# A change to a kernel

A Trainium2 kernel in raw Bass. Each change is traced through the code before it is run; then its result is given, and at the end why.

## The inputs

The reference program's inputs, by name, type and shape:

~~~text
L0_attn_hidden_states: float32 [8, 512, 128]
L0_attn_ln1_g: float32 [128]
L0_attn_ln1_b: float32 [128]
L0_attn_ln2_g: float32 [128]
L0_attn_ln2_b: float32 [128]
L0_attn_q_U: float32 [128, 16, 48]
L0_attn_q_V: float32 [16, 48, 8]
L0_attn_q_b: float32 [16, 8]
L0_attn_k_U: float32 [128, 16, 48]
L0_attn_k_V: float32 [16, 48, 8]
L0_attn_k_b: float32 [16, 8]
L0_attn_v_U: float32 [128, 16, 48]
L0_attn_v_V: float32 [16, 48, 8]
L0_attn_v_b: float32 [16, 8]
L0_attn_out_U: float32 [128, 96]
L0_attn_out_V: float32 [96, 128]
L0_attn_out_b: float32 [128]
L0_attn_fc1_U: float32 [128, 64]
L0_attn_fc1_V: float32 [64, 512]
L0_attn_fc1_b: float32 [512]
L0_attn_fc2_U: float32 [512, 64]
L0_attn_fc2_V: float32 [64, 128]
L0_attn_fc2_b: float32 [128]
L0_ffn_norm_weight: float32 [128]
L0_ffn_router_w: float32 [8, 128]
L0_ffn_sw1: float32 [128, 512]
L0_ffn_sb1: float32 [512]
L0_ffn_sw2: float32 [512, 128]
L0_ffn_sb2: float32 [128]
L0_ffn_ew1: float32 [8, 128, 512]
L0_ffn_eb1: float32 [8, 512]
L0_ffn_ew2: float32 [8, 512, 128]
L0_ffn_eb2: float32 [8, 128]
L0_c: float32 [8, 128]
L0_wmod: float32 [128, 768]
~~~

## The kernel

This version passes the check below. Parts that the changes do not touch are left out, as marked.

~~~python
import math
import struct
from contextlib import ExitStack
import concourse.bass as bass
from concourse import mybir
F32 = mybir.dt.float32
BF16 = mybir.dt.bfloat16
U32 = mybir.dt.uint32
I32 = mybir.dt.int32
ALU = mybir.AluOpType
ACT = mybir.ActivationFunctionType
AXIS = mybir.AxisListType
P = 128
B, S, D = 8, 512, 128
NT = S // P
# ... lines 16 to 51 left out
T_AT, Q_AT, K_AT, K_OUT_AT, LOAD_AT, V_AT = -9, -9, -8, -7, -6, -3
# ... lines 53 to 57 left out
def batch_at(n, offset):
    b, left = divmod(n - offset, GROUPS)
    return b if left == 0 and 0 <= b < B else None
# ... lines 61 to 88 left out
RING = ring_order()
PLACE = {one: k for k, one in enumerate(RING)}
RING_BANK = [k % 3 if k < len(RING) - 4 else 2 for k in range(len(RING))]
BY_ACT = {one: k for k, one in enumerate(one for one in RING if one[0] in "MTKVQU")}
BY_DVE = {one: k for k, one in enumerate(one for one in RING if one[0] in "OB")}
def layer_order():
# ... lines 95 to 99 left out
    return {one: k for k, one in enumerate(order)}
# ... lines 101 to 123 left out
def wait(eng, sem, value):
    if not isinstance(value, int) or value > 0:
        eng.wait_ge(sem, value)
# ... lines 127 to 148 left out
def adaln_block(nc, a, out):
    ctx = ExitStack()
    with ctx:
# ... lines 152 to 155 left out
        def sem(name):
            return ctx.enter_context(nc.semaphore(name))
# ... lines 158 to 168 left out
        ident = sb("ident", [P, P])
# ... lines 170 to 187 left out
        mod_sb = second.take(B, 2 * D)
        ps_s2 = pb("ps_s2", [P, 4, 512])
# ... lines 190 to 192 left out
        mod_d = dram("mod_d", (B, 6 * D))
# ... lines 194 to 205 left out
        def attend():
# ... lines 207 to 222 left out
            mod = work[0:B, at:at + 6 * D].rearrange("b (k d) -> b k d", d=D)
# ... lines 224 to 235 left out
            qk_f = second.take(2, S)
            qk_rest = second.take(2, S)
            qk_part = second.take(2, 3, S, dt=BF16)
# ... lines 239 to 256 left out
            upper_k = sb("upper_k", [P, P], BF16, until=front)
            probs = work[:].rearrange("p (b n) -> p b n", b=2)
            c_loaded, cols_loaded, pairs_loaded, small_loaded = sem("c_loaded"), sem("cols_loaded"), sem("pairs_loaded"), sem("small_loaded")
# ... lines 260 to 266 stand in the diff
            x_scaled, h_ready, h_stats, h_moments = sem("x_scaled"), sem("h_ready"), sem("h_stats"), sem("h_moments")
            h_eps, h_rstd, xn_ready, h_biased = sem("h_eps"), sem("h_rstd"), sem("xn_ready"), sem("h_biased")
            after_stats, after_moments, after_eps, after_rstd = sem("after_stats"), sem("after_moments"), sem("after_eps"), sem("after_rstd")
            after_ready, after_stored, after_biased = sem("after_ready"), sem("after_stored"), sem("after_biased")
            filled = {u: sem("filled_" + u) for u in ("T", "Q", "K", "V", "M", "O", "U")}
            act_emptied, dve_emptied, zero_rows = sem("act_emptied"), sem("dve_emptied"), sem("zero_rows")
            qk_rest_ready, qk_mid, qk_low = sem("qk_rest_ready"), sem("qk_mid"), sem("qk_low")
            qk_stored, st_loaded = sem("qk_stored"), [sem(f"st_loaded{g}") for g in range(GROUPS)]
            max_split, max_stored, max_loaded = sem("max_split"), sem("max_stored"), [sem("max_loaded0"), sem("max_loaded1")]
            s1_done, max_taken = sem("s1_done"), sem("max_taken")
            s2_done, exp_done, pv_done = sem("s2_done"), sem("exp_done"), sem("pv_done")
            ctx_out, ctx_stored, ctx_loaded, sum_loaded = sem("ctx_out"), [sem("ctx_stored0"), sem("ctx_stored1")], sem("ctx_loaded"), sem("sum_loaded")
# ... lines 279 to 284 stand in the diff
            gate_b, shared_w1, shared_w2 = early.take(B, D), early.take(FF), early.take(NF, D)
            sb2_all, router_t = early.take(D), early.take(E)
            DENSE = 8
# ... lines 288 to 348 left out
            with nc.Block() as block:
                @block.sync
                def _(sp):
# ... lines 352 to 356 left out
                    for k in range(2):
                        sp.dma_start(q_d[k, len(PRODUCTS)].rearrange("p (c s) -> p c s", c=2),
                                     zeros[:].bitcast(BF16).unsqueeze(1).to_broadcast([P, 2, S // 2])).then_inc(zero_rows, 16)
                    sp.dma_start(cols[:], a["cols"]).then_inc(cols_loaded, 16)
                    sp.dma_start(x_sb[:, 2 * NT:3 * NT, :], x_tok[:, 2 * NT:3 * NT, :]).then_inc(x_loaded[1], 16)
                    sp.dma_start(out_b_all, a["out_b"].partition_broadcast(P)).then_inc(small_loaded, 16)
                    sp.dma_start(fc2_bias[:], a["fc2_b"].partition_broadcast(P)).then_inc(small_loaded, 16)
                    for dst, name in ((out_ut, "out_ut"), (out_v, "out_v"), (fc1_ut, "fc1_ut"), (fc1_v, "fc1_v"),
                                      (fc2_ut, "fc2_ut"), (fc2_v, "fc2_v")):
                        sp.dma_start(dst, a[name]).then_inc(small_loaded, 16)
                    sp.wait_ge(mod_copied, 1)
                    sp.wait_ge(mod_ready, 1)
# ... lines 369 to 376 stand in the diff
                            for g in range(GROUPS):
                                wait(sp, st_loaded[g], 64 * (b - 1))
                        dst = (q_d, k_d)[m][b % 2, 0:len(PRODUCTS)].rearrange("k p s -> p k s")
                        part = qk_part[:, m]
# ... lines 381 to 384 left out
                        else:
                            sp.dma_start(dst[:, 0:3], part[:, 0:1].to_broadcast([P, 3, S])).then_inc(qk_stored, 16)
                            sp.dma_start(dst[:, 3:5], part[:, 1:2].to_broadcast([P, 2, S])).then_inc(qk_stored, 16)
# ... lines 388 to 403 left out
                    def store_max(m):
                        wait(sp, act_emptied, BY_ACT["M", m] + 1)
# ... lines 406 to 432 left out
                    def move_rec(b):
# ... lines 434 to 438 left out
                        sp.dma_start(rec_rows[:], rec_d.unsqueeze(1).to_broadcast([HEADS, DH, S])).then_inc(rec_loaded, 16)
                    def step(n):
                        for g, later in ((0, 0), (1, 0), (2, 1), (3, 2)):
                            b = batch_at(n, LOAD_AT + later)
                            if b is not None:
                                load_stack(b, g)
                        if batch_at(n, CTX_AT) is not None:
# ... lines 446 to 448 left out
                        if batch_at(n, K_OUT_AT - 1) is not None:
                            store_stack(batch_at(n, K_OUT_AT - 1), 0)
                        if batch_at(n, K_OUT_AT) is not None:
                            store_stack(batch_at(n, K_OUT_AT), 1)
# ... lines 453 to 456 left out
                        if batch_at(n, CTX_AT) is not None:
                            move_rec(batch_at(n, CTX_AT))
                        if batch_at(n, AFTER_OUT_AT) is not None:
                            b = batch_at(n, AFTER_OUT_AT)
                            sp.wait_ge(act_emptied, BY_ACT["U", b] + 1)
                            wait(sp, after_stored, 16 * b)
                            sp.dma_start(after_d[b], after_t[:]).then_inc(after_stored, 16)
                        if n == EARLY_STEP:
                            sp.wait_ge(h_ready, NT * B)
                            sp.wait_ge(filled["V"], B)
                            sp.wait_ge(qk_low, 2 * B)
                            sp.wait_ge(qk_stored, 16 * 6 * B)
                            sp.wait_ge(mod_stored, 32)
                            sp.wait_ge(after_stored, 16 * DEEP)
                            sp.dma_start(x2_t[:], after_d[0:DEEP].rearrange("b p s -> p b s")).then_inc(x2_loaded[0], 16)
                            for k, at in enumerate((2, 3, 4)):
                                sp.dma_start(gate_rows[:, :, k * D:(k + 1) * D], mod_d[:, at * D:(at + 1) * D].partition_broadcast(P))\
# ... lines 474 to 477 left out
                            sp.dma_start(sb2_all[:], a["sb2"].partition_broadcast(P)).then_inc(dense_loaded, 16)
                            sp.dma_start(gate_b[:], mod_d[:, 5 * D:6 * D].partition_broadcast(P)).then_inc(dense_loaded, 16)
                        if n == MOD_STEP:
                            sp.wait_ge(mod_ready, 4)
                            sp.dma_start(mod_d[:, 2 * D:6 * D], mod[:, 2:6, :].rearrange("b k d -> b (k d)")).then_inc(mod_stored, 16)
# ... lines 483 to 517 left out
                def _(pool):
                    def rstd_of(k, b, moments_ready, eps_added, ready):
                        m = b % 2
                        pool.wait_ge(moments_ready, NT * (b + 1))
                        pool.tensor_tensor(var_eps[:, k, m, :], moments[:, k, m, :, 1], ln_eps[:], ALU.add).then_inc(eps_added, 1)
                        pool.wait_ge(eps_added, b + 1)
                        pool.tensor_tensor(rstd[:, k, m, :], var_eps[:, k, m, :], half_neg[:], ALU.pow).then_inc(ready, 1)
                    def x_rstd_of(b):
                        rstd_of(0, b, x_moments, x_eps, x_rstd)
                    def h_rstd_of(b):
                        rstd_of(1, b, h_moments, h_eps, h_rstd)
# ... lines 529 to 532 left out
                    pool.memset(ident[:], 0.0).then_inc(consts, 1)
                    pool.memset(later_q[:], 0.0).then_inc(consts, 1)
                    pool.memset(ident_h[:], 0.0).then_inc(consts, 1)
                    pool.memset(lower_k[:], 0.0).then_inc(consts, 1)
                    pool.memset(upper_k[:], 0.0).then_inc(consts, 1)
# ... lines 538 to 545 stand in the diff
                                       pattern=[[-1, P]], channel_multiplier=1).then_inc(consts2, 1)
                    for half in range(2):
                        rows = slice(HALF * half, HALF * half + HALF)
                        done = 3 + 3 * half
                        pool.wait_ge(consts2, done)
                        pool.affine_select(out=ident_h[rows], in_=ident_h[rows], compare_op=ALU.not_equal, fill=1.0, base=0,
                                           pattern=[[-1, HALF]], channel_multiplier=1).then_inc(consts2, 1)
                        for k, (tensor, base) in enumerate(((lower_k, 0), (upper_k, HALF))):
                            pool.wait_ge(consts2, done + k + 1)
                            pool.affine_select(out=tensor[rows], in_=tensor[rows], compare_op=ALU.is_ge, fill=MASKED, base=base,
                                               pattern=[[-1, P]], channel_multiplier=1).then_inc(consts2, 1)
                    pool.wait_ge(consts2, 9)
# ... lines 558 to 570 stand in the diff
                        pool.tensor_tensor(qk_part[:, m, 2], qk_rest[:, m], qk_part[:, m, 1], ALU.subtract).then_inc(qk_low, 1)
                    def split_max(m):
                        done = SPLIT_OPS * m
# ... lines 574 to 576 left out
                        pool.tensor_scalar(neg_part[:, 0], taken, -1.0, None, ALU.mult).then_inc(max_split, 1)
                        pool.wait_ge(max_split, done + 1)
                        pool.tensor_tensor(neg_left[:, 0], taken, neg_part[:, 0], ALU.add).then_inc(max_split, 1)
                        pool.wait_ge(max_split, done + 2)
                        pool.tensor_scalar(neg_part[:, 1], neg_left[:, 0], -1.0, None, ALU.mult).then_inc(max_split, 1)
                        pool.wait_ge(max_split, done + 3)
                        pool.tensor_tensor(neg_left[:, 1], neg_left[:, 0], neg_part[:, 1], ALU.add).then_inc(max_split, 1)
                        pool.wait_ge(max_split, done + 4)
                        pool.tensor_scalar(neg_part[:, 2], neg_left[:, 1], -1.0, None, ALU.mult).then_inc(max_split, 1)
                    def step(n):
# ... lines 587 to 595 stand in the diff
                        if batch_at(n, REC_AT) is not None:
                            b_out = batch_at(n, REC_AT)
                            pool.wait_ge(rec_loaded, 16 * (b_out + 1))
                            pool.wait_ge(ctx_loaded, 16 * JH * (b_out + 1))
                            wait(pool, filled["O"], b_out)
                            pool.tensor_tensor(ctx_n[:], ctx_t[:], rec_rows[:], ALU.mult).then_inc(ctx_ready, 1)
                        if b is not None:
                            qk_remainder(b, 1)
                        for offset, of in ((STATS_AT, x_rstd_of), (H_STATS_AT, h_rstd_of)):
                            later = batch_at(n, offset)
                            if later is not None and later >= NORM_EARLY:
                                of(later)
                        if batch_at(n, AFTER_STATS_AT) is not None:
                            after_rstd_of(batch_at(n, AFTER_STATS_AT))
                        b = batch_at(n, AFTER_OUT_AT)
                        if b is not None:
# ... lines 612 to 615 left out
                            pool.tensor_tensor(hh, hh, fc2_bias[:].unsqueeze(1).to_broadcast([P, NT, D]), ALU.add).then_inc(after_biased, 1)
                        b = batch_at(n, 3)
                        if b is not None:
# ... lines 619 to 622 left out
                            pool.tensor_tensor(hh, hh, out_bias[:].unsqueeze(1).to_broadcast([P, NT, D]), ALU.add).then_inc(h_biased, 1)
# ... lines 624 to 627 left out
                    def root_of(b):
                        m = b % 2
                        pool.wait_ge(d_x_moments, (NT + 1) * (b + 1))
                        pool.tensor_tensor(d_var_eps[:, 0, :], d_moments[:, m, :, 1], ln_eps[:], ALU.add).then_inc(d_x_eps, 1)
# ... lines 632 to 634 left out
                        pool.tensor_tensor(shift[:, m, :], neg_mean[:, m, :], d_rstd[:, 0, m, :], ALU.mult).then_inc(x_shift, 1)
                    def rms_of(b):
                        m = b % 2
                        pool.wait_ge(squared, NT * (b + 1))
                        pool.tensor_tensor(mean_sq[:], sum_sq[:, m, :], per_d[:], ALU.mult).then_inc(averaged, 1)
                        pool.wait_ge(averaged, b + 1)
                        pool.tensor_tensor(d_var_eps[:, 1, :], mean_sq[:], rms_eps[:], ALU.add).then_inc(n3_eps, 1)
# ... lines 642 to 687 left out
                def _(act):
# ... lines 689 to 695 left out
                    for stack in q_st:
                        act.activation(stack[:].rearrange("p g j s -> p (g j s)").bitcast(F32), zeros[:, 0:1].to_broadcast([P, GROUPS * JH * S // 2]), ACT.Copy)\
                            .then_inc(q_zeroed, 1)
                    for v in v_sb:
                        act.activation(v[:].rearrange("p i h e -> p (i h e)"),
                                       zeros[:, 0:1].to_broadcast([P, NT * HEADS * 32]), ACT.Copy, bias=1.0).then_inc(v_ones, 1)
                    def exp_unit(n, u):
# ... lines 703 to 710 left out
                        src = ps_s2[:, 2 * (u % 2):2 * (u % 2) + 2, 0:len(js) * length // 2]
                        act.activation(dst, src, ACT.Exp, scale=SCALE).then_inc(exp_done, 1)
                    def empty_t(b):
# ... lines 714 to 717 left out
                        act.activation(x_t[:, b % 2], ring("T", b), ACT.Identity, bias=col("ln1_b"), scale=col("ln1_g")).then_inc(act_emptied, 1)
                    def empty_qk(b, m):
                        act.wait_ge(filled["QK"[m]], b + 1)
                        wait(act, qk_rest_ready, 2 * (b - 1) + m + 1)
                        act.activation(qk_f[:, m], ring("QK"[m], b), ACT.Identity, bias=col("qk"[m] + "_b"))
                        wait(act, qk_stored, 16 * 6 * b)
                        act.activation(qk_part[:, m, 0], ring("QK"[m], b), ACT.Identity, bias=col("qk"[m] + "_b")).then_inc(act_emptied, 1)
                    def qk_middle(b, m):
                        act.wait_ge(qk_rest_ready, 2 * b + m + 1)
                        act.activation(qk_part[:, m, 1], qk_rest[:, m], ACT.Copy).then_inc(qk_mid, 1)
                    def empty_v(b):
                        act.wait_ge(filled["V"], b + 1)
                        wait(act, pv_done, GROUPS * (b - 1))
                        act.activation(v_sb[b % 2][:, :, :, 0:DH].rearrange("p i h e -> p (i h) e"),
                                       ring("V", b).rearrange("p (n e) -> p n e", e=DH), ACT.Copy).then_inc(act_emptied, 1)
                    def empty_max(m):
                        act.wait_ge(filled["M"], m + 1)
                        wait(act, max_stored, 16 * m)
                        act.activation(max_rows[:], ring("M", m)[0:MROWS * JH * NT, 0:P // 2].bitcast(BF16), ACT.Copy).then_inc(act_emptied, 1)
# ... lines 737 to 740 left out
                    def empty_after(b):
                        act.wait_ge(filled["U"], b + 1)
                        wait(act, after_stored, 16 * b)
                        act.activation(after_t[:], ring("U", b), ACT.Identity, bias=col("ln2_b"), scale=col("ln2_g")).then_inc(act_emptied, 1)
                    def step(n):
                        has = 0 <= n < NG
                        if n == 1:
                            act.wait_ge(mod_stored, 32)
                        if has:
                            exp_unit(n, 0)
                        if batch_at(n, AFTER_OUT_AT) is not None:
# ... lines 752 to 757 left out
                        if b is not None:
# ... lines 759 to 764 left out
                        if batch_at(n, T_AT) is not None:
                            empty_t(batch_at(n, T_AT))
                        if b is not None:
                            empty_qk(b, 1)
                        if batch_at(n, V_AT) is not None:
                            empty_v(batch_at(n, V_AT))
                        if batch_at(n, Q_AT) is not None:
# ... lines 772 to 775 left out
                        if b is not None:
# ... lines 777 to 785 left out
                    def gelu(b):
                        wait(act, fc2_done, b)
                        for k in range(NF):
                            act.wait_ge(layer_filled, LAYERS["F", b, k] + 1)
                            act.activation(hidden[:, k, :], ps_s2[:, LAYERS["F", b, k] % 4, :], ACT.Gelu_apprx_tanh,
# ... lines 791 to 803 left out
                    def relu(b):
                        wait(act, l2_done, b)
                        for k in range(NF):
                            act.wait_ge(layer_filled, LAYERS["L", b, k] + 1)
                            act.activation(s_hidden[:, k, :], ps_s2[:, LAYERS["L", b, k] % 4, :], ACT.Relu, bias=col("sb1", k)).then_inc(layer_emptied, 1)
# ... lines 809 to 831 left out
                            act.activation(n3_t[:, S * (n - 1):S * n], ps_s1[:, 0, :], ACT.Copy, scale=col("norm_w")).then_inc(n3t_out, 1)
                @block.tensor
                def _(pe):
# ... lines 835 to 840 stand in the diff
                            for half in range(2):
                                rows = slice(HALF * half, HALF * half + RANK)
                                at = DH * (PAIRS * m + k)
# ... lines 844 to 851 stand in the diff
                        if same:
                            before = RING[same[-1]]
                            if before[0] == "S":
                                pe.wait_ge(max_taken, before[1] + 1)
                            elif before in BY_ACT:
                                pe.wait_ge(act_emptied, BY_ACT[before] + 1)
                            else:
                                pe.wait_ge(dve_emptied, BY_DVE[before] + 1)
                        return ring(name, k)
# ... lines 861 to 866 stand in the diff
                            mm = pe.matmul(ps_s2[:, 3, k * P:(k + 1) * P], fc2_ut[:, k * P:(k + 1) * P], fc2_v, start=True, stop=True)
                        mm.then_inc(small_done, 1)
                    def bias_product():
                        pe.wait_ge(small_copied, 4)
                        pe.matmul(bank("B", 0)[:, 0:D], vb_wide, w_out[:], start=True, stop=True).then_inc(small_done, 1)
                    def transpose_x(b):
                        pe.wait_ge(xn_ready, NT * (b + 1))
                        into = bank("T", b)
                        for i in range(NT):
                            mm = pe.transpose(into[:, i * P:(i + 1) * P], xn[:, b % 2, i, :], ident[:])
                        mm.then_inc(filled["T"], 1)
                    def transpose_after(b):
                        pe.wait_ge(after_ready, NT * (b + 1))
                        into = bank("U", b)
                        for i in range(NT):
                            mm = pe.transpose(into[:, i * P:(i + 1) * P], after_n[:, i, :], ident[:])
                        mm.then_inc(filled["U"], 1)
                    def project(b, m):
                        if b == 0 and m == 0:
                            pe.wait_ge(w_qkv_ready, 6)
                        pe.wait_ge(act_emptied, BY_ACT["T", b] + 1)
                        pe.matmul(bank("QK"[m], b), w_qkv[:, m, :], x_t[:, b % 2], start=True, stop=True).then_inc(filled["QK"[m]], 1)
                    def project_v(b):
                        into = bank("V", b)
                        pe.wait_ge(act_emptied, BY_ACT["T", b] + 1)
# ... lines 892 to 894 left out
                    def s1(m, *units):
# ... lines 896 to 898 left out
                        for u in units:
# ... lines 900 to 906 left out
                            pe.matmul(diag, ident_b[:], later_q[:].unsqueeze(1).to_broadcast([P, len(js), P]), start=True, stop=False,
                                      skip_group_check=True)
                            for k, j in enumerate(js):
# ... lines 910 to 916 left out
                    def s2(n, u):
# ... lines 918 to 925 left out
                        banks = [ps_s2[:, 2 * (u % 2) + half, 0:len(js) // 2 * length].rearrange("p (j s) -> p j s", s=length) for half in range(2)]
                        for stationary, at in ((lower_k, 0), (upper_k, HALF)):
                            for half in range(2):
                                whole = slice(HALF * half, HALF * half + HALF)
                                near = ident_h[whole].unsqueeze(1).to_broadcast([HALF, len(js) // 2, HALF])
                                pe.matmul(banks[half][:, :, at:at + HALF], stationary[whole], near, start=(at == 0), stop=False,
                                          skip_group_check=True)
                        for k, j in enumerate(js):
# ... lines 934 to 937 left out
                    def context(p, kt):
# ... lines 939 to 942 left out
                        if kt == 0:
                            wait(pe, ctx_out, p)
                            if g == 0:
                                pe.wait_ge(act_emptied, BY_ACT["V", b] + 1)
# ... lines 947 to 960 left out
                    def step(n):
# ... lines 962 to 966 left out
                        if m == 0:
                            pe.wait_ge(small_copied, 4)
                            pe.wait_ge(mod_copied, 2)
# ... lines 970 to 974 left out
                        if batch_at(n, OUT_AT) is not None:
# ... lines 976 to 984 left out
                        if batch_at(n, T_AT) is not None:
                            transpose_x(batch_at(n, T_AT))
                        if batch_at(n, K_AT) is not None:
                            project(batch_at(n, K_AT), 1)
                        if batch_at(n, V_AT) is not None:
                            project_v(batch_at(n, V_AT))
                        s1(m, 6, 7)
                        if batch_at(n, Q_AT) is not None:
# ... lines 993 to 996 left out
                        if batch_at(n, AFTER_T_AT) is not None:
# ... lines 998 to 1000 left out
                    def layer_bank(name, b, k):
                        wait(pe, layer_emptied, LAYERS[name, b, k] - 3)
                        return ps_s2[:, LAYERS[name, b, k] % 4, :]
# ... lines 1004 to 1032 left out
                    def transpose_n3(b):
                        pe.wait_ge(n3_ready, NT * (b + 1))
                        wait(pe, n3t_out, b)
                        for i in range(NT):
                            mm = pe.transpose(ps_s1[:, 0, i * P:(i + 1) * P], n3x[:, 0, NT * b + i, 0:D], ident[:])
# ... lines 1038 to 1047 left out
                    def counts(b):
# ... lines 1049 to 1051 left out
                        pe.matmul(count_cols, ones_b[:], seen[:].unsqueeze(1).to_broadcast([P, NT, E]), start=True, stop=False, skip_group_check=True)
# ... lines 1053 to 1082 left out
                def _(dve):
# ... lines 1084 to 1092 left out
                            else:
                                dve.wait_ge(x_loaded[2], 16)
                        stats_of(0, x_sb, b, i, x_stats)
# ... lines 1096 to 1108 stand in the diff
                    def normalise(b, i):
                        if i == 0:
                            dve.wait_ge(h_rstd, b + 1)
                            wait(dve, filled["T"], b - 1)
                        dve.tensor_scalar(xn[:, b % 2, i, :], h_sb[:, NT * b + i, :], moments[:, 1, b % 2, i, 0:1],
                                          rstd[:, 1, b % 2, i:i + 1], ALU.subtract, ALU.mult).then_inc(xn_ready, 1)
# ... lines 1115 to 1118 left out
                    def normalise_after(b, i):
# ... lines 1120 to 1122 left out
                        dve.tensor_scalar(after_n[:, i, :], h_sb[:, NT * b + i, :], moments[:, 2, b % 2, i, 0:1],
                                          rstd[:, 2, b % 2, i:i + 1], ALU.subtract, ALU.mult).then_inc(after_ready, 1)
                    def stats_all_x(b):
                        for i in range(NT):
                            stats_x(b, i)
                        for i in range(NT):
                            moments_of(0, b, i, x_stats, x_moments)
                    def norm_all(b):
                        for i in range(NT):
                            scale_x(b, i)
                        for i in range(NT):
                            shift_x(b, i)
                        for i in range(NT):
                            stats_h(b, i)
                        for i in range(NT):
                            moments_of(1, b, i, h_stats, h_moments)
# ... lines 1139 to 1141 left out
                    def gates():
                        dve.wait_ge(mod_done, 2)
                        dve.tensor_copy(mod[:, 2:6, :], ps_pv[0:B, 0:512].rearrange("b (k d) -> b k d", d=D)).then_inc(mod_copied, 1)
                        dve.wait_ge(mod_copied, 2)
                        dve.tensor_scalar(mod[:, 4, :], mod[:, 4, :], 1.0, None, ALU.add).then_inc(mod_ready, 1)
                        for n, k in enumerate((2, 5)):
                            dve.tensor_scalar(gate_sign[:, n, :], mod[:, k, :], 0.0, 2.0, ALU.is_ge, ALU.mult).then_inc(mod_steps, 1)
                            dve.tensor_scalar(gate_abs[:, n, :], mod[:, k, :], -1.0, 0.25, ALU.mult, ALU.max).then_inc(mod_steps, 1)
                        dve.wait_ge(mod_steps, 4)
                        for n, k in enumerate((2, 5)):
                            dve.tensor_tensor(gate_abs[:, n, :], gate_abs[:, n, :], mod[:, k, :], ALU.max).then_inc(mod_steps, 1)
                        dve.wait_ge(mod_steps, 6)
                        for n, k in enumerate((2, 5)):
                            dve.scalar_tensor_tensor(mod[:, k, :], gate_sign[:, n, :], -1.0, gate_abs[:, n, :],
                                                     ALU.add, ALU.mult).then_inc(mod_ready, 1)
                    dve.memset(zeros[:], 0.0).then_inc(v_zeroed, 1)
                    dve.wait_ge(c_exped, 1)
                    dve.tensor_scalar(c_one, c_exp, 1.0, None, ALU.add).then_inc(c_steps, 1)
                    dve.wait_ge(c_steps, 1)
# ... lines 1161 to 1173 stand in the diff
                        order = "p (e k t) -> p t k e" if m < 2 else "p (k t e) -> p t k e"
                        kept = w_qkv[:, m, :].rearrange(order, k=PAIRS, t=2)
                        for half in range(2):
# ... lines 1177 to 1182 stand in the diff
                    dve.tensor_copy(w_out[:], ps_s2[:, 0, 0:D]).then_inc(small_copied, 1)
                    dve.wait_ge(cols_loaded, 16)
                    dve.tensor_scalar(vb_wide, zeros[:], col("v_b"), None, ALU.add).then_inc(small_copied, 1)
                    dve.tensor_copy(w_fc1[:], ps_s2[:, 2, :]).then_inc(small_copied, 1)
                    dve.tensor_copy(w_fc2[:].rearrange("p k d -> p (k d)"), ps_s2[:, 3, :]).then_inc(small_copied, 1)
                    def layer_norm(n, u):
                        second = u == 7
                        b = batch_at(n, STATS_AT)
                        if b is not None and b >= NORM_EARLY:
# ... lines 1192 to 1197 left out
                        if b is not None and b >= NORM_EARLY:
# ... lines 1199 to 1204 left out
                        if b is not None and b >= NORM_EARLY:
# ... lines 1206 to 1211 left out
                        if b is not None and b >= NORM_EARLY:
# ... lines 1213 to 1215 left out
                        if b is not None:
# ... lines 1217 to 1222 left out
                        if b is not None:
# ... lines 1224 to 1234 left out
                    def step(n):
                        m = n + LAG
                        if n == BIAS_STEP:
                            dve.wait_ge(small_done, 2)
                            dve.wait_ge(small_loaded, 16 * SMALL)
                            dve.tensor_tensor(out_bias[:], ring("B", 0)[:, 0:D], out_b_all, ALU.add).then_inc(dve_emptied, 1)
                        for u in range(NS1):
                            if 0 <= m < NG:
                                take_max(m, u)
                            if u == 3 and batch_at(n, OUT_AT) is not None:
# ... lines 1245 to 1248 left out
                                dve.tensor_tensor(hh, ring("O", b).rearrange("p (i d) -> p i d", d=D), hh, ALU.add).then_inc(dve_emptied, 1)
                            if u in (3, 7):
                                layer_norm(n, u)
                            if u == 10 and batch_at(n, CTX_AT) is not None:
# ... lines 1253 to 1262 left out
                    def x_stats_of(b):
# ... lines 1264 to 1270 left out
                        dve.tensor_scalar(neg_mean[:, m, :], d_moments[:, m, :, 0], -1.0, None, ALU.mult).then_inc(d_x_moments, 1)
                    def gate_row(k, b):
                        return gate_rows[:, b:b + 1, k * D:(k + 1) * D].to_broadcast([P, NT, D])
                    def h3_of(b):
                        dve.wait_ge(x_hat_ready, NT * (b + 1))
                        wait(dve, n3_ready, NT * (b - 1))
                        dve.tensor_tensor(h3[:, b % 2], x_hat[:], gate_row(2, b), ALU.mult).then_inc(h3_steps, 1)
                        dve.wait_ge(h3_steps, 2 * b + 1)
                        dve.tensor_tensor(h3[:, b % 2], h3[:, b % 2], gate_row(1, b), ALU.add).then_inc(h3_steps, 1)
                    def gate_mlp(b):
# ... lines 1281 to 1284 left out
                        dve.tensor_tensor(gated[:], ps_pv[:].rearrange("p (i d) -> p i d", d=D), h_sb[:, NT * b:NT * (b + 1), :], ALU.add)\
                            .then_inc(summed, 1)
                        dve.wait_ge(summed, b + 1)
                        dve.tensor_tensor(gated[:], gated[:], gate_row(0, b), ALU.mult).then_inc(x_done, 1)
                        dve.wait_ge(x_done, 2 * b + 1)
                        dve.tensor_tensor(x_all, x_all, gated[:], ALU.add).then_inc(x_done, 1)
                        dve.wait_ge(x_done, 2 * b + 2)
                    def gate_shared(b):
# ... lines 1293 to 1296 left out
                        dve.tensor_tensor(part[:], ps_m.rearrange("p (i d) -> p i d", d=D),
                                          sb2_all[:].unsqueeze(1).to_broadcast([P, NT, D]), ALU.add).then_inc(part_steps, 1)
                        dve.wait_ge(part_steps, 3 * b + 1)
                        dve.tensor_tensor(part[:], part[:], gate_b[:, b:b + 1, :].to_broadcast([P, NT, D]), ALU.mult).then_inc(part_steps, 1)
                        dve.wait_ge(part_steps, 3 * b + 2)
                        dve.tensor_tensor(h_sb[:, NT * b:NT * (b + 1), :], x_sb[:, NT * b:NT * (b + 1), :], part[:], ALU.add).then_inc(part_steps, 1)
# ... lines 1303 to 1305 left out
                    def pick_two(b):
                        dve.wait_ge(exped, b + 1)
                        chain(dve.tensor_scalar(capped[:], score[:], 1.0, None, ALU.add))
# ... lines 1309 to 1312 left out
                        for c in range(2):
                            chain(dve.tensor_reduce(best[:, c], src[:], AXIS.X, ALU.max))
                            chain(dve.tensor_tensor(equal[:], src[:], best[:, c].unsqueeze(2).to_broadcast(shape), ALU.is_equal))
                            chain(dve.tensor_tensor(equal[:], equal[:], first_of[:].unsqueeze(1).to_broadcast(shape), ALU.mult))
                            chain(dve.tensor_reduce(tie[:], equal[:], AXIS.X, ALU.max))
                            chain(dve.tensor_tensor(chosen[:, c], equal[:], tie[:].unsqueeze(2).to_broadcast(shape), ALU.is_equal))
                            if c == 0:
                                chain(dve.scalar_tensor_tensor(capped[:], chosen[:, 0], -4.0, score[:], ALU.mult, ALU.add))
                                src = capped
                        dve.tensor_tensor(chosen_any[:], chosen[:, 0], chosen[:, 1], ALU.add).then_inc(chosen_ready, 1)
                    def place(b):
                        at = NT * b
                        chain(dve.tensor_tensor(total[:], best[:, 0], best[:, 1], ALU.add))
                        chain(dve.tensor_scalar(total[:], total[:], 1e-6, None, ALU.add))
                        chain(dve.reciprocal(tie[:], total[:]))
                        for c in range(2):
                            chain(dve.tensor_tensor(n3x[:, c, at:at + NT, D + 1:D + 2].rearrange("p t a -> p (t a)"), best[:, c], tie[:], ALU.mult))
                        dve.wait_ge(counted, b + 1)
                        chain(dve.tensor_tensor(slot_of[:], count_cols, region_at[:].unsqueeze(1).to_broadcast(shape), ALU.add))
                        for c in range(2):
                            chain(dve.tensor_tensor(equal[:], chosen[:, c], slot_of[:], ALU.mult))
                            chain(dve.tensor_reduce(slot_f[:, c], equal[:], AXIS.X, ALU.add))
                        dve.tensor_copy(slots[:, :, at:at + NT], slot_f[:]).then_inc(slots_ready, 1)
                        chain(dve.tensor_reduce(added[:], chosen_any[:].rearrange("p t e -> p e t"), AXIS.X, ALU.add))
                        dve.tensor_tensor(seen[:], seen[:], added[:], ALU.add).then_inc(totals, 1)
                    def map_tiles():
                        counts = total_cols
                        dve.wait_ge(counted, B + 1)
                        chain(dve.tensor_tensor(fill_f[:], counts, region_at[:], ALU.add))
                        dve.tensor_copy(fill_at[:], fill_f[:]).then_inc(fill_known, 1)
                        per_expert = [P, E, B * S // SLOTS]
                        chain(dve.tensor_tensor(over[:], counts.unsqueeze(2).to_broadcast(per_expert), steps_of[:].unsqueeze(1).to_broadcast(per_expert),
                                                ALU.is_gt))
                        chain(dve.tensor_reduce(ends[:, 0, E // 2:], over[:], AXIS.X, ALU.add))
                        chain(dve.tensor_scalar(left[:], ends[:, 0, E // 2:], -1.0, float(N_REGION), ALU.mult, ALU.add))
# ... lines 1348 to 1391 left out
        def experts():
            HALVES, BUF = SLOTS // P, 4
            with ExitStack() as own:
# ... lines 1395 to 1416 left out
                with nc.Block() as block:
                    @block.sync
                    def _(sp):
# ... lines 1420 to 1430 left out
                        sp.dma_start(gate_b[:], mod_d[:, 5 * D:6 * D].partition_broadcast(P)).then_inc(gate_loaded, 16)
# ... lines 1432 to 1492 left out
                    def _(dve):
                        def body(st):
# ... lines 1495 to 1500 left out
                            dve.tensor_tensor(biased[:], ps_s1[:, k % 2, 0:HALVES * D].rearrange("p (c d) -> p c d", d=D),
                                              bias2[:, k].unsqueeze(1).to_broadcast([P, HALVES, D]), ALU.add).then_inc(bias_added, 1)
                            dve.wait_ge(bias_added, t + 1)
                            for c in range(HALVES):
                                dve.tensor_scalar(res[:, k, c], biased[:, c], rows[:, k, c, D + 1:D + 2], None, ALU.mult).then_inc(res_ready, 1)
                        tiles(dve, body)
        def combine():
            DEEP = 4
            with ExitStack() as own:
# ... lines 1510 to 1514 left out
                with nc.Block() as block:
# ... lines 1516 to 1529 left out
                    def _(dve):
                        for b in range(B):
# ... lines 1532 to 1534 left out
                            dve.tensor_tensor(routed[:, k], got[:, k, 0], got[:, k, 1], ALU.add).then_inc(mixed, 1)
# ... lines 1536 to 1538 left out
                            dve.tensor_tensor(routed[:, k], routed[:, k], gate_b[:, b:b + 1, :].to_broadcast([P, NT, D]), ALU.mult).then_inc(mixed, 1)
                            dve.wait_ge(mixed, 3 * b + 2)
                            dve.tensor_tensor(routed[:, k], routed[:, k], h_sb[:, NT * b:NT * (b + 1), :], ALU.add).then_inc(mixed, 1)
# ... lines 1542 to 1594 left out
~~~

## The check

Each version is built for the chip and then run in the instruction-level simulator with its race detector on. The run must end, and the outputs must be finite and agree with the reference within bounds. A version can fail by a data race, a semaphore race, a deadlock, NaN or inf, wrong values, a read of memory that it has not written, or a refusal by the build. The simulator fills memory that was never written with NaN and refuses most reads of bytes that still belong to an earlier tile.

## Change 1, to the kernel above

~~~diff
--- before.py
+++ after.py
@@ -260,7 +260,7 @@
             x_loaded = [sem(f"x_loaded{k}") for k in range(3)]
             c_exped, c_steps, silu_ready = sem("c_exped"), sem("c_steps"), sem("silu_ready")
             mod_done, mod_copied, mod_steps, mod_ready = sem("mod_done"), sem("mod_copied"), sem("mod_steps"), sem("mod_ready")
-            mod_stored, mod_spread = sem("mod_stored"), [sem("mod_spread0"), sem("mod_spread1")]
+            mod_stored, mod_spread, mod_wide = sem("mod_stored"), sem("mod_spread"), sem("mod_wide")
             pairs_done, w_qkv_ready, small_done, small_copied = sem("pairs_done"), sem("w_qkv_ready"), sem("small_done"), sem("small_copied")
             consts, consts2, k_ones, v_ones, q_zeroed = sem("consts"), sem("consts2"), sem("k_ones"), sem("v_ones"), sem("q_zeroed")
             x_stats, x_moments, x_eps, x_rstd = sem("x_stats"), sem("x_moments"), sem("x_eps"), sem("x_rstd")
@@ -279,6 +279,10 @@
             rec_ready, rec_stored, rec_loaded, ctx_ready = sem("rec_ready"), sem("rec_stored"), sem("rec_loaded"), sem("ctx_ready")
             def ring(name, k):
                 return ps_r[:, RING_BANK[PLACE[name, k]], :]
+            def wide_rows(b):
+                return ps_s2[:, 2, 2 * D * b:2 * D * (b + 1)]
+            def rows_of(b, k):
+                return wide_rows(b)[:, k * D:(k + 1) * D] if b < 2 else mod_sb[:, b, k * D:(k + 1) * D]
             SPLIT_OPS, SMALL, EXPS_OF = 5, 8, (2, 4, 5, 6)
             late, early = Carve(arena), Carve(arena_early)
             n3x, n3_t = late.take(2, B * NT, ROW), late.take(B * S)
@@ -369,8 +373,7 @@
                     sp.dma_start(mod_d[:, 0:2 * D], mod[:, 0:2, :].rearrange("b k d -> b (k d)")).then_inc(mod_stored, 16)
                     sp.dma_start(x_sb[:, 3 * NT:, :], x_tok[:, 3 * NT:, :]).then_inc(x_loaded[2], 16)
                     sp.wait_ge(mod_stored, 16)
-                    for k, (lo, hi) in enumerate(((0, 2), (2, B))):
-                        sp.dma_start(mod_sb[:, lo:hi, :], mod_d[lo:hi, 0:2 * D].partition_broadcast(P)).then_inc(mod_spread[k], 16)
+                    sp.dma_start(mod_sb[:, 2:B, :], mod_d[2:B, 0:2 * D].partition_broadcast(P)).then_inc(mod_spread, 16)
                     def store_stack(b, m):
                         wait(sp, qk_low, 2 * b + m + 1)
                         if m == 0 and b >= 2:
@@ -538,8 +541,6 @@
                     pool.wait_ge(consts, 7)
                     pool.affine_select(out=ident[:], in_=ident[:], compare_op=ALU.not_equal, fill=1.0, base=0,
                                        pattern=[[-1, P]], channel_multiplier=1).then_inc(consts2, 1)
-                    x_rstd_of(0)
-                    x_rstd_of(1)
                     pool.wait_ge(consts2, 1)
                     pool.tensor_copy(ident_b[:], ident[:]).then_inc(consts2, 1)
                     pool.affine_select(out=later_q[:], in_=later_q[:], compare_op=ALU.is_ge, fill=MASKED, base=0,
@@ -558,13 +559,14 @@
                     one_one = struct.unpack("<f", struct.pack("<I", 0x3F803F80))[0]
                     for stack in k_st:
                         pool.memset(stack[:].bitcast(F32), one_one).then_inc(k_ones, 1)
-                    h_rstd_of(0)
-                    h_rstd_of(1)
+                    for b in range(2):
+                        x_rstd_of(b)
+                        h_rstd_of(b)
                     pool.memset(rms_eps[:], RMS_EPS)
                     pool.memset(per_d[:], 1.0 / D)
                     def qk_remainder(b, m):
                         pool.wait_ge(act_emptied, BY_ACT["QK"[m], b] + 1)
-                        wait(pool, qk_low, 2 * (b - 1) + m + 1)
+                        wait(pool, qk_low, 2 * b if b == 1 else 2 * (b - 1) + m + 1)
                         pool.tensor_tensor(qk_rest[:, m], qk_f[:, m], qk_part[:, m, 0], ALU.subtract).then_inc(qk_rest_ready, 1)
                     def qk_lowest(b, m):
                         pool.wait_ge(qk_mid, 2 * b + m + 1)
@@ -587,9 +589,10 @@
                         if 0 <= n + LAG - 1 < NG:
                             split_max(n + LAG - 1)
                         b = batch_at(n, K_AT)
+                        b = b if b != 0 else None
                         if b is not None:
                             qk_remainder(b, 0)
-                        if batch_at(n, K_OUT_AT) is not None:
+                        if batch_at(n, K_OUT_AT) not in (None, 0):
                             qk_lowest(batch_at(n, K_OUT_AT), 1)
                         if b is not None:
                             qk_lowest(b, 0)
@@ -835,6 +838,11 @@
                     pe.wait_ge(silu_ready, 1)
                     pe.matmul(ps_m[0:B, 0:2 * D], c_silu, w_mod[:, 0:2 * D], start=True, stop=True).then_inc(mod_done, 1)
                     pe.matmul(ps_pv[0:B, 0:512], c_silu, w_mod[:, 2 * D:6 * D], start=True, stop=True).then_inc(mod_done, 1)
+                    pe.wait_ge(consts2, 1)
+                    pe.wait_ge(mod_copied, 1)
+                    pe.wait_ge(mod_ready, 1)
+                    for b in range(2):
+                        pe.matmul(wide_rows(b), ident[0:B, b:b + 1].to_broadcast([B, P]), mod[:, 0:2, :], start=True, stop=True).then_inc(mod_wide, 1)
                     pe.wait_ge(pairs_loaded, 64)
                     for m in range(3):
                         for k in range(PAIRS):
@@ -844,8 +852,6 @@
                                 mm = pe.matmul(ps_s2[:, half, at:at + DH], u_t[rows, m, k, :], v_t[rows, m, k, :], start=True, stop=True)
                     mm.then_inc(pairs_done, 1)
                     pe.wait_ge(consts2, 9)
-                    pe.wait_ge(mod_copied, 1)
-                    pe.wait_ge(mod_ready, 1)
                     def bank(name, k):
                         at = PLACE[name, k]
                         same = [k for k in range(at) if RING_BANK[k] == RING_BANK[at]]
@@ -861,6 +867,7 @@
                     def small_weights():
                         pe.wait_ge(small_loaded, 16 * SMALL)
                         pe.wait_ge(w_qkv_ready, 6)
+                        pe.wait_ge(h_ready, 2 * NT)
                         pe.matmul(ps_s2[:, 0, 0:D], out_ut, out_v, start=True, stop=True)
                         pe.matmul(ps_s2[:, 2, :], fc1_ut, fc1_v, start=True, stop=True)
                         for k in range(NF):
@@ -1096,13 +1103,16 @@
                     def scale_x(b, i):
                         if i == 0:
                             dve.wait_ge(x_rstd, b + 1)
-                            dve.wait_ge(mod_spread[b >= 2], 16)
+                            if b < 2:
+                                dve.wait_ge(mod_wide, 2)
+                            else:
+                                dve.wait_ge(mod_spread, 16)
                         dve.scalar_tensor_tensor(scaled[:, i, :], x_sb[:, NT * b + i, :], moments[:, 0, b % 2, i, 0:1],
-                                                 mod_sb[:, b, D:2 * D], ALU.subtract, ALU.mult).then_inc(x_scaled, 1)
+                                                 rows_of(b, 1), ALU.subtract, ALU.mult).then_inc(x_scaled, 1)
                     def shift_x(b, i):
                         dve.wait_ge(x_scaled, NT * b + i + 1)
                         dve.scalar_tensor_tensor(h_sb[:, NT * b + i, :], scaled[:, i, :], rstd[:, 0, b % 2, i:i + 1],
-                                                 mod_sb[:, b, 0:D], ALU.mult, ALU.add).then_inc(h_ready, 1)
+                                                 rows_of(b, 0), ALU.mult, ALU.add).then_inc(h_ready, 1)
                     def stats_h(b, i):
                         dve.wait_ge(h_ready, NT * b + i + 1)
                         stats_of(1, h_sb, b, i, h_stats)
@@ -1161,13 +1171,12 @@
                     dve.reciprocal(c_rec, c_one).then_inc(c_steps, 1)
                     dve.wait_ge(c_steps, 2)
                     dve.tensor_tensor(c_silu, c_t, c_rec, ALU.mult).then_inc(silu_ready, 1)
-                    stats_all_x(0)
                     dve.wait_ge(mod_done, 1)
                     dve.tensor_copy(mod[:, 0, :], ps_m[0:B, 0:D]).then_inc(mod_copied, 1)
                     dve.tensor_scalar(mod[:, 1, :], ps_m[0:B, D:2 * D], 1.0, None, ALU.add).then_inc(mod_ready, 1)
+                    stats_all_x(0)
+                    norm_all(0)
                     stats_all_x(1)
-                    for b in range(2):
-                        norm_all(b)
                     normalise_all(0)
                     dve.wait_ge(pairs_done, 1)
                     for m in range(3):
@@ -1177,6 +1186,12 @@
                             at = PAIRS * DH * m
                             dve.tensor_copy(kept[:, half], ps_s2[:, half, at:at + PAIRS * DH].rearrange("p (k e) -> p k e", e=DH))\
                                 .then_inc(w_qkv_ready, 1)
+                    norm_all(1)
+                    for m in range(2):
+                        dve.wait_ge(act_emptied, BY_ACT["QK"[m], 0] + 1)
+                        dve.tensor_tensor(qk_rest[:, m], qk_f[:, m], qk_part[:, m, 0], ALU.subtract).then_inc(qk_rest_ready, 1)
+                        dve.wait_ge(qk_mid, m + 1)
+                        dve.tensor_tensor(qk_part[:, m, 2], qk_rest[:, m], qk_part[:, m, 1], ALU.subtract).then_inc(qk_low, 1)
                     normalise_all(1)
                     gates()
                     dve.wait_ge(small_done, 1)
~~~

### Trace

1. The hunks in order.
   - Semaphores: `mod_spread` becomes one semaphore and `mod_wide` is new.
   - Views: `wide_rows(b)` is `ps_s2` bank 2, columns 256b to 256b+255. `rows_of` picks PSUM for b < 2 and `mod_sb` otherwise.
   - SP: one DMA fills `mod_sb[:, 2:B]`.
   - Pool: `x_rstd_of(0/1)` moves down and interleaves with `h_rstd_of`. `qk_remainder` waits for 2 when b is 1. Batch 0 is skipped in `step`.
   - PE: two row-spread matmuls are added, the `mod_copied`/`mod_ready` waits move up, and `small_weights` gains an `h_ready` wait.
   - DVE: `scale_x` and `shift_x` read `rows_of`, the norm order changes, and batch 0's QK remainder and lowest part are computed here.

2. Semaphore names. Two spread semaphores are replaced by `mod_spread` and `mod_wide`, so the total is unchanged. The printed waits use `mod_spread` unindexed. Closed.

3. Do the wide matmuls give the right rows? The stationary operand is `ident[0:B, b:b+1].to_broadcast([B, P])`, K=8 and M=128, all columns e_b. The output is mod[b, :] on all 128 partitions. The moving `mod[:, 0:2, :]` has 256 elements at partitions 0..7, like `ident[0:B]`. The output is 256 fp32, 1 KiB; both batches fill exactly one 2 KiB bank. The second `start=True` clears written bits in the bank but not the data of batch 0, as the Trainium skill's PSUM page states, and nothing accumulates there. Values are right.

4. Is the operand shape legal? The moving AP is [8, 2, 128] and the output [128, 256]. The counts agree, and `mod`'s rows for k = 0, 1 are contiguous. Printed matmuls elsewhere mostly match ranks on both sides, so a builder that demanded equal rank would refuse. No printed line shows such a demand, and the Trainium skill does not say. This remains a small open risk. The step-0 stationary has unit partition step in dim 0, which is the addressing rule for operands.

5. Who writes the inputs? `ident` gets its memset and then its `affine_select` with the first `consts2` increment. `wait_ge(consts2, 1)` covers it, since the next increments come only after Pool's own wait for 1. `mod[:, 0]` and `mod[:, 1]` are covered by `mod_copied` 1 and `mod_ready` 1. DVE now issues these before `stats_all_x(0)`, so no cycle arises: DVE waits only for `mod_done` 1, which PE gives earlier. `gates` later changes only slots 2 to 5.

6. Who else touches bank 2 of `ps_s2`? The pair products use `ps_s2[:, half, ...]`, banks 0 and 1, while DVE reads bank 2. Different banks do not collide. `small_weights` writes banks 0, 2 and 3. The new `pe.wait_ge(h_ready, 2 * NT)` asks for 8, the count after `shift_x(1, 3)`. Each `shift_x` waits for its `x_scaled`, so every bank-2 read in `scale_x` has also finished. `s2` and the dense layers come after `small_copied` 4, which follows. Closed.

7. DVE operands: `scalar_tensor_tensor` has one SBUF tensor, one PSUM tensor and an SBUF pointer scalar. At most one tensor input from PSUM is allowed, and that holds. Shapes are [P, 128] each. `scale_x(b, 0)` waits `mod_wide` 2, which covers both batches.

8. `mod_sb[:, 0:2]` is no longer written. Its printed readers go through `rows_of`, which uses it only for b ≥ 2; `mod_spread` 16 is a single DMA's full count.

9. Does the early chain cycle?
   - DVE: stats x0, norm 0 (needs `x_rstd` 1), stats x1, normalise 0 (needs `h_rstd` 1), pairs, norm 1 (needs `x_rstd` 2).
   - Pool: x0, h0, x1, h1. x0 waits `x_moments` 4; h0 waits `h_moments` 4 from norm 0; x1 waits `x_moments` 8; h1 waits `h_moments` 8 from norm 1.
   - Pool's masks and `k_ones` come before x0 and need nothing from DVE norms. PE's pairs need no Pool result past `consts2` 1.
   - The order is consistent.

10. Batch 0 QK on DVE.
   - `act_emptied` for Q0 needs T0, which needs `xn_ready` 4 and, on PE, `w_qkv_ready` 6. DVE has issued both before this block.
   - DVE writes rest and raises `qk_rest_ready` to 1. ACT's middle raises `qk_mid` to 1, then DVE's low raises `qk_low` to 1.
   - K0 follows at step -8. `empty_qk(0, 1)` has non-positive waits. `qk_middle(0, 1)` gives `qk_mid` 2.

11. Could PE need DVE before K0? `small_weights` now needs `h_ready` 8, and `norm_all(1)` precedes the QK block, so wherever it is called it can be met. `small_copied` 4 is awaited at `m == 0`. `LAG` is not printed, but s1 needs loaded K stacks, whose first load is at step -6, after K0 at -8. `transpose_x(1)` is at step -9 + GROUPS, after K0 provided GROUPS is at least 2. No cycle is found.

12. Are `qk_low` and `qk_rest_ready` now raised by two engines without order? DVE gives 1 and 2. Pool's first increment of `qk_rest_ready` (3) follows `wait(pool, qk_low, 2 * b)`, value 2, and its `qk_low` 3 follows `qk_mid` 3, later still. Waits for 1 and 2 can be met only by DVE. The final total is 2 + 14 = 16 = 2B, as `EARLY_STEP` asks.

13. Skipped Pool work: `b` becomes None for batch 0, so `qk_remainder(0, 0)`, `qk_lowest(0, 0)` and `qk_remainder(0, 1)` vanish; `not in (None, 0)` removes `qk_lowest(0, 1)`. That is exactly the set done on DVE. The later `b = batch_at(n, AFTER_OUT_AT)` is reassigned.

14. Buffer reuse at batch 1: Pool overwrites `qk_rest` after `qk_low` 2, which DVE reached after both `qk_mid` counts, so ACT's reads are over. ACT rewrites `qk_f[:, m]` after `qk_rest_ready` m+1, when DVE's subtract has read it. `qk_part` is rewritten after `qk_stored` 96, and part 1 only after rest 3. All ordered. The carving of `second` against setup buffers is partly left out.

15. Weighing: every followed dependency closes. The riskiest new access is DVE's read of `ps_s2` bank 2 against `small_weights`, closed by `pe.wait_ge(h_ready, 2 * NT)`. The remaining doubts are the rank mismatch in the wide matmul and hidden aliases. The forecast is a pass.

Verdict before the run: it passes the check (chance of passing: 80 in 100).

### Result

The version passed the check. It also gave the right result on a Trainium2 chip.

## Why change 1 passed

A near version failed with a data race:

~~~text
PsumBankConflict: PSUM bank conflict (core 0): DVE READ(ps_s2) and the earlier PE WRITE(ps_s2) both use PSUM bank 2, partitions 0-31, and nothing orders them: the earlier instruction is PE instruction #4 and engine DVE is only synchronized with PE instructions through #3.
Prior Instruction I-3150 :  PE Matmult out=[dt.float32@ps_s2_set+1280:[[2048, 128], [1, 256]]] in=[dt.float32@arena_set+5568:[[26624, 8], [1, 256]], dt.float32@ident_set+1:[[128, 8], [0, 128]]] start_tensor_calc=True stop_tensor_calc=True tile_size=(32, 128) tile_position=(0, 0)  update:S[mod_wide]++1
[cut]
~~~

From that version to this one:

~~~diff
--- before.py
+++ after.py
@@ -1105,5 +1105,5 @@
                             dve.wait_ge(x_rstd, b + 1)
                             if b < 2:
-                                dve.wait_ge(mod_wide, b + 1)
+                                dve.wait_ge(mod_wide, 2)
                             else:
                                 dve.wait_ge(mod_spread, 16)
~~~

The easiest place to break was PSUM bank 2. `wide_rows(b)` puts batch 0 in columns 0 to 255 and batch 1 in columns 256 to 511 of `ps_s2[:, 2]`, so the two matmuls fill one 2 KiB bank. DVE reads batch 0's half in `scale_x(0, 0)`. PE may still be writing batch 1's half unless DVE waits for both matmuls. `dve.wait_ge(mod_wide, 2)` does that.

The near version had `dve.wait_ge(mod_wide, b + 1)`, which is 1 for batch 0. Its message names a DVE read of `ps_s2` and the PE write I-3150 at `ps_s2_set+1280`. That offset is 2 * 512 + 256, the start of batch 1's half, and DVE was synchronized with PE only through #3 while the write is #4. The columns are disjoint, yet it is a conflict.

The deciding rule is stated by the message and by the Trainium skill's PSUM page: two engines may not be in one bank and quadrant at once, whichever bytes they touch.

At the other end, `pe.wait_ge(h_ready, 2 * NT)` is 8. It lets `small_weights` write bank 2 only after the last `shift_x` of batch 1. No run without that line is shown.

The trace in hindsight. The forecast was right. Step 7 holds the deciding fact: "`scale_x(b, 0)` waits `mod_wide` 2, which covers both batches". It gives no reason why batch 0 needs the second matmul. Step 15 ranks `small_weights` as riskiest, and that end is closed too.

Step 10 is false in "`empty_qk(0, 1)` has non-positive waits". `act.wait_ge(filled["QK"[m]], b + 1)` waits for 1; only the `qk_rest_ready` and `qk_stored` waits come to 0. Its order still holds, since `project(0, 1)` raises `filled["K"]`.

The pass settles the rank doubt of step 4; the near message prints the moving operand as [1, 256] on 8 partitions. Steps 6, 11 and 14 lean on left-out lines for `s2`, `LAG`, `GROUPS` and the carving.

To carry over. When a change makes an engine read PSUM directly and several matmuls share that bank and quadrant, check that the first read waits for the last matmul into them that does not itself wait for that read, not just the one that wrote its columns, and that the bank's next writer waits for the last read.
